# A change to a kernel

A Trainium2 kernel in Tile for eight cores. Each change is traced through the code before it is run; then its result is given, and at the end why.

## The inputs

From the reference program:

~~~python
kernel_name = 'mk_recurrent_d1_jaxref_r8_dd72ae'
~~~

The reference program's inputs, by name, type and shape, before any split over the cores:

~~~text
L0_attn_x: bfloat16 [4, 256, 512]
L0_attn_wq: bfloat16 [512, 512]
L0_attn_wk: bfloat16 [512, 16]
L0_attn_wv: bfloat16 [512, 16]
L0_attn_wo: bfloat16 [512, 512]
L0_ffn_w1: bfloat16 [1376, 512]
L0_ffn_w3: bfloat16 [1376, 512]
L0_ffn_w2: bfloat16 [512, 1376]
L0_ffn_lora_A1: bfloat16 [16, 512]
L0_ffn_lora_B1: bfloat16 [1376, 16]
L0_ffn_lora_A3: bfloat16 [16, 512]
L0_ffn_lora_B3: bfloat16 [1376, 16]
L0_ffn_lora_A2: bfloat16 [16, 1376]
L0_ffn_lora_B2: bfloat16 [512, 16]
~~~

## The kernel

This version passes the check below.

~~~python
import numpy as np
import ml_dtypes
from concourse import mybir, bass
from concourse.libnrt import PhysicalAddress, get_dma_mask_from_physical, logical_to_physical_core_id
ACT = mybir.ActivationFunctionType
ALU = mybir.AluOpType
AX = mybir.AxisListType
f32 = mybir.dt.float32
bf = mybir.dt.bfloat16
QUAD = ("core_b", "hbm")
ALL = [list(range(8))]
POOL = mybir.EngineType.Pool
PE, ACTE, DVE = mybir.EngineType.PE, mybir.EngineType.Activation, mybir.EngineType.DVE
BIG = 1e30
NORM_LIMIT = 256.0
def input_shard_spec():
    return {
        "L0_attn_x": ("core_a", None, None),
        "L0_ffn_w1": (QUAD, None),
        "L0_ffn_w3": (QUAD, None),
        "L0_ffn_w2": (None, QUAD),
        "L0_ffn_lora_B1": (QUAD, None),
        "L0_ffn_lora_B3": (QUAD, None),
        "L0_ffn_lora_A2": (None, QUAD),
    }
def _peer(arm, rank):
    node = arm.node_id_4
    logical = arm.logical - arm.logical % 8 + rank
    phys = logical_to_physical_core_id(logical, node)
    pa = PhysicalAddress.from_phys(phys, node_id=node)
    return pa.pnc, pa.rid, get_dma_mask_from_physical(arm.pa.phys, phys)
def _mask(arm, src, dst):
    base = arm.logical - arm.logical % 8
    node = arm.node_id_4
    return get_dma_mask_from_physical(logical_to_physical_core_id(base + src, node), logical_to_physical_core_id(base + dst, node))
def _constants():
    ident = np.eye(128, dtype=np.float32)
    key = np.arange(128)
    kpos = 2 * (key % 64) + key // 64
    masks = [(kpos[:, None] <= (2 * np.arange(64) + t)[None, :]).astype(np.float32) for t in range(2)]
    blk = (key[:, None] // 16 == np.arange(8)[None, :]).astype(np.float32)
    quarter = np.full((128, 1), 0.25, np.float32)
    one = np.ones((128, 1), np.float32)
    cst = np.concatenate([ident] + masks + [blk, quarter, one], axis=1).astype(ml_dtypes.bfloat16)
    par = ((key // 16) % 2).astype(np.float32)
    parf = np.stack([1 - par, par], axis=1).astype(np.float32)
    return np.concatenate([cst, parf.view(ml_dtypes.bfloat16)], axis=1)
def kernel(tc, ins, outs):
    nc = tc.nc
    x = ins["L0_attn_x"]
    wq, wk, wv, wo = (ins["L0_attn_" + n] for n in ("wq", "wk", "wv", "wo"))
    w1, w3, w2 = (ins["L0_ffn_" + n] for n in ("w1", "w3", "w2"))
    A1, B1, A3, B3, A2, B2 = (ins["L0_ffn_lora_" + n] for n in ("A1", "B1", "A3", "B3", "A2", "B2"))
    out = outs[0]
    cst_d = nc.inline_tensor(_constants(), name="cst")
    with (
        tc.sbuf_pool(name="sb", bufs=1) as sb,
        tc.sbuf_pool(name="wk", bufs=3) as wkp,
        tc.psum_pool(name="psS", bufs=2) as psS,
        tc.psum_pool(name="psB", bufs=4) as psB,
        tc.manual_schedule(engines={PE, ACTE, DVE, POOL}),
    ):
        def T(shape, dt=bf, name=None):
            return sb.tile(shape, dt, name=name)
        def PB(dt=f32):
            return psB.tile([128, 512 if dt == f32 else 1024], dt, name="pb")
        xg = x[:, :, :].rearrange("b (p t) d -> p b t d", t=2)
        x_sb = T([128, 4, 512], name="x_sb")
        cst = T([128, 270], name="cst_sb")
        wk_sb = T([128, 4, 16], name="wk_sb")
        wv_sb = T([128, 4, 16], name="wv_sb")
        wq_sb = T([128, 4, 512], name="wq_sb")
        wo_sb = T([128, 4, 512], name="wo_sb")
        wm = [T([86, 4, 512], name=f"w{i}m") for i in (1, 3)]
        w2_sb = T([128, 4, 344], name="w2_sb")
        A13 = T([128, 512], name="A13")
        A2_sb = T([16, 344], name="A2_sb")
        B13 = [T([86, 64], name=f"B{i}s") for i in (1, 3)]
        B2_sb = T([128, 4, 16], name="B2_sb")
        half = T([128, 4], f32, name="half")
        warm = T([128, 512], name="warm")
        eps = T([128, 1], f32, name="eps")
        oall = [T([128, 8, 256], name=f"oall{h}") for h in range(2)]
        yrv = [T([128, 512], name=f"yrv{k}") for k in range(3)]
        va = T([128, 2, 17], name="va")
        P1 = [T([128, 16, 128], name=f"P1{jp}") for jp in range(2)]
        nc.vector.memset(warm[:], 0.0)
        nc.sync.dma_start(out=x_sb[:, 0:2, :], in_=xg[:, 0])
        nc.scalar.dma_start(out=wm[0][:, 0:2, :], in_=w1[0:172, :].rearrange("(c p) d -> p c d", p=86))
        nc.sync.dma_start(out=cst[:], in_=cst_d[:])
        nc.scalar.dma_start(out=wm[0][:, 2:4, :], in_=w1[172:344, :].rearrange("(c p) d -> p c d", p=86))
        nc.sync.dma_start(out=x_sb[:, 2:4, :], in_=xg[:, 1])
        for i, B in enumerate((B1, B3)):
            nc.gpsimd.dma_start(out=B13[i][:], in_=B[:, :].rearrange("(p c) r -> p (c r)", c=4))
        for i, A in enumerate((A1, A3)):
            for g in range(2):
                nc.gpsimd.dma_start(out=A13[64 * i + 32 * g:64 * i + 32 * g + 16, :], in_=A[:, :])
        nc.scalar.dma_start(out=wm[1][:], in_=w3[:, :].rearrange("(c p) d -> p c d", p=86))
        nc.scalar.dma_start(out=wk_sb[:], in_=wk[:, :].rearrange("(p c) d -> p c d", c=4))
        nc.sync.dma_start(out=wv_sb[:], in_=wv[:, :].rearrange("(p c) d -> p c d", c=4))
        nc.sync.dma_start(out=wq_sb[:], in_=wq[:, :].rearrange("(p c) d -> p c d", c=4))
        nc.sync.dma_start(out=w2_sb[:], in_=w2[:, :].rearrange("(c p) h -> p c h", p=128))
        nc.gpsimd.memset(half[:], -0.5)
        nc.sync.dma_start(out=wo_sb[:], in_=wo[:, :].rearrange("(c p) d -> p c d", p=128))
        ident = cst[:, 0:128]
        blk = cst[:, 256:264]
        quarter, one = cst[:, 264:265], cst[:, 265:266]
        par = cst[:, 266:270].bitcast(f32)
        def warmup(n):
            pw = PB()
            for _ in range(n):
                nc.tensor.matmul(pw[:], warm[:, 0:128], warm[:], start=True, stop=True)
        warmup(8)
        own = nc.tensor.partition_id() % 4
        bat = (own // 2) * 2
        own_v = nc.vector.partition_id() % 4
        par_v = own_v % 2
        bat_v = (own_v // 2) * 2
        expz = T([128, 1], name="expz")
        nc.scalar.activation(expz[:], warm[:, 0:1], ACT.Exp)
        st = T([128, 4, 6], f32, name="st")
        mv = T([128, 4, 2], f32, name="mv")
        rs = T([128, 2, 4], f32, name="rs")
        xn = T([128, 4, 512], name="xn")
        xT = T([128, 4, 4, 128], name="xT")
        wkr = T([128, 4, 8, 16], name="wkr")
        sums = T([128, 4], f32, name="sums")
        junk = T([128, 512], name="junk")
        def stats():
            for s in range(3):
                nc.vector.bn_stats(st[:, s, :], x_sb[:, s, :])
                if s == 1:
                    for q in range(2):
                        nc.vector.bn_aggr(mv[:, q, :], st[:, q, :])
                    nc.vector.tensor_scalar(rs[:, 0, 0:2], mv[:, 0:2, 1], 1e-5, None, op0=ALU.add)
                    nc.gpsimd.tensor_tensor(rs[:, 1, 0:2], rs[:, 0, 0:2], half[:, 0:2], op=ALU.pow)
            nc.scalar.activation(junk[:], x_sb[:, 3, :], ACT.Copy, accum_out=sums[:, 0:1])
            nc.scalar.activation(junk[:], x_sb[:, 3, :], ACT.Square, accum_out=sums[:, 1:2])
            nc.vector.bn_aggr(mv[:, 2, :], st[:, 2, :])
            nc.vector.tensor_scalar(mv[:, 3, 0:1], sums[:, 0:1], 1.0 / 512, None, op0=ALU.mult)
            nc.vector.tensor_tensor(sums[:, 2:3], mv[:, 3, 0:1], mv[:, 3, 0:1], op=ALU.mult)
            nc.vector.scalar_tensor_tensor(mv[:, 3, 1:2], sums[:, 1:2], 1.0 / 512, sums[:, 2:3], op0=ALU.mult, op1=ALU.subtract)
            nc.vector.tensor_scalar(rs[:, 0, 2:4], mv[:, 2:4, 1], 0.0, 1e-5, op0=ALU.max, op1=ALU.add)
            nc.gpsimd.tensor_tensor(rs[:, 1, 2:4], rs[:, 0, 2:4], half[:, 2:4], op=ALU.pow)
        def norm(s):
            nc.vector.tensor_scalar(xn[:, s, :], x_sb[:, s, :], mv[:, s, 0:1], rs[:, 1, s:s + 1], op0=ALU.subtract, op1=ALU.mult)
        def flip(s):
            pt = PB(bf)
            for c in range(4):
                nc.tensor.transpose(pt[:, c * 128:(c + 1) * 128], xn[:, s, c::4], ident)
            ptv = pt[:, 0:512].rearrange("p (c t) -> p c t", c=4)
            if s % 2:
                nc.scalar.copy(xT[:, s, :, :], ptv)
            else:
                nc.vector.tensor_copy(xT[:, s, :, :], ptv)
        BT = T([128, 344], name="BT")
        B2T = T([16, 512], name="B2T")
        wT = [T([128, 4, 344], name=f"wT{i}") for i in range(2)]
        def bflip():
            pb = PB(bf)
            for i in range(2):
                for c in range(4):
                    nc.tensor.transpose(pb[32 * i:32 * i + 16, c * 86:c * 86 + 86], B13[i][:, c * 16:c * 16 + 16], ident[0:86, 0:86], tile_position=(0, 32 * i))
            for i in range(2):
                for g in range(2):
                    r, o = 32 * i, 64 * i + 32 * g
                    nc.scalar.activation(BT[o:o + 16, :].rearrange("r (p c) -> r c p", c=4), pb[r:r + 16, 0:344].rearrange("r (c p) -> r c p", c=4), ACT.Copy, scale=2.0)
        def b2flip():
            pb = PB(bf)
            for c in range(4):
                nc.tensor.transpose(pb[0:16, c * 128:c * 128 + 128], B2_sb[:, c, :], ident)
            nc.scalar.activation(B2T[:], pb[0:16, 0:512], ACT.Copy, scale=2.0)
        def wflip(i, c0):
            p = [PB(), PB()]
            for g in range(2):
                r = slice(64 * i + 32 * g, 64 * i + 32 * g + 16)
                nc.tensor.matmul(p[g][:, 0:344], A13[r, c0 + g::4], BT[r, :], start=True, stop=False, tile_position=(r.start, 0))
            for g in range(2):
                for t in range(4):
                    nc.tensor.matmul(p[g][:, t * 86:t * 86 + 86], wm[i][:, t, c0 + g::4], ident[0:86, 0:86], start=False, stop=t == 3)
                if g and i:
                    nc.vector.tensor_copy(wT[i][:, c0 + g, :], p[g][:, 0:344])
                else:
                    nc.scalar.copy(wT[i][:, c0 + g, :], p[g][:, 0:344])
        HT = ((0, 128), (128, 128), (256, 88))
        w2T = [T([hn, 512], name=f"w2T{h0}") for h0, hn in HT]
        def w2flip(i):
            h0, hn = HT[i]
            p = PB()
            nc.tensor.matmul(p[0:hn, :], A2_sb[:, h0:h0 + hn], B2T[:], start=True, stop=False)
            for c in range(4):
                nc.tensor.matmul(p[0:hn, c * 128:(c + 1) * 128], w2_sb[:, c, h0:h0 + hn], ident, start=False, stop=c == 3)
            if i == 1:
                nc.scalar.activation(w2T[i][:], p[0:hn, :], ACT.Copy, scale=0.5)
            else:
                nc.vector.tensor_scalar(w2T[i][:], p[0:hn, :], 0.5, None, op0=ALU.mult)
        stats()
        nc.gpsimd.dma_start(out=A2_sb[:], in_=A2[:, :])
        nc.gpsimd.dma_start(out=B2_sb[:], in_=B2[:, :].rearrange("(c p) r -> p c r", p=128))
        bflip()
        wflip(0, 0)
        norm(0)
        norm(1)
        wflip(0, 2)
        flip(0)
        norm(2)
        flip(1)
        norm(3)
        wflip(1, 0)
        nc.vector.tensor_copy(wkr[:], wk_sb[:].unsqueeze(2).to_broadcast([128, 4, 8, 16]))
        flip(2)
        flip(3)
        nc.gpsimd.memset(va[:, :, 16:17], 1.0)
        for t in P1:
            nc.gpsimd.memset(t[:, :, 0:64], 0.0)
        for t in oall:
            nc.gpsimd.memset(t[:], 0.0)
        wflip(1, 2)
        def keys(kt, c):
            return xT[:, bass.ds(bat, 2), c, kt * 64:kt * 64 + 64]
        pk, pv = PB(), PB()
        for kt in range(2):
            for c in range(4):
                nc.tensor.matmul(pk[:, kt * 128:kt * 128 + 128], wkr[:, c].rearrange("p r d -> p (r d)"), keys(kt, c), start=c == 0, stop=c == 3)
        for s in range(4):
            for c in range(4):
                nc.tensor.matmul(pv[:, s * 16:s * 16 + 16], xT[:, s, c, :], wv_sb[:, c, :], start=c == 0, stop=c == 3)
        kk = [T([128, 256], name=f"kk{e}") for e in range(2)]
        for e in range(2):
            nc.vector.tensor_scalar(kk[e][:], pk[:, 0:256], par[:, e:e + 1], None, op0=ALU.mult)
        for kt in range(2):
            for t in range(2):
                nc.vector.tensor_copy(va[64 * t:64 * t + 64, kt, 0:16], pv[64 * kt:64 * kt + 64, bass.ds((bat_v + t) * 16, 16)])
        pq = PB()
        for m in range(4):
            for c in range(4):
                nc.tensor.matmul(pq[:, m * 128:(m + 1) * 128], wq_sb[:, c, m * 128:(m + 1) * 128], xT[:, bass.ds(own, 1), c, :].rearrange("p o t -> p (o t)"), start=c == 0, stop=c == 3)
        qT = T([128, 4, 128], name="qT")
        nc.scalar.copy(qT[:], pq[:].rearrange("p (m q) -> p m q", m=4))
        tri = cst[:, 128:256]
        P0 = {}
        def scores0(e, jp):
            s = psS.tile([128, 2, 512], f32, name="s")
            for jj in range(2):
                r = slice(32 * (jp * 2 + jj), 32 * (jp * 2 + jj) + 32)
                nc.tensor.matmul(s[:, jj, :], kk[e][r, 0:128], qT[r, :, :], start=True, stop=True, tile_position=(r.start, 0))
            p = T([128, 8, 128], name=f"P0{e}{jp}")
            nc.scalar.activation(p[:].rearrange("p (j m) q -> p j (m q)", j=2), s[:], ACT.Exp, scale=0.25)
            nc.vector.tensor_tensor(p[:, :, 0:64], p[:, :, 0:64], tri[:, bass.ds(par_v * 64, 64)].unsqueeze(1).to_broadcast([128, 8, 64]), op=ALU.mult)
            P0[e, jp] = p
        def scores1(jp):
            s = psS.tile([128, 2, 512], f32, name="s")
            for e in range(2):
                for jj in range(2):
                    r = slice(32 * (jp * 2 + jj), 32 * (jp * 2 + jj) + 32)
                    nc.tensor.matmul(s[:, jj, e * 256:e * 256 + 256], kk[e][r, 128:256], qT[r, :, 64:128], start=True, stop=True, tile_position=(r.start, 0))
            p = P1[jp]
            nc.scalar.activation(p[:, :, 64:128].rearrange("p (j m) q -> p j m q", j=2), s[:].rearrange("p j (m q) -> p j m q", q=64), ACT.Exp, scale=0.25)
            nc.vector.tensor_tensor(p[:, :, 64:128], p[:, :, 64:128], tri[:, bass.ds(par_v * 64, 64)].unsqueeze(1).to_broadcast([128, 16, 64]), op=ALU.mult)
        gt, ph = [], {}
        def ffn(i, w):
            h0, hn = HT[i]
            p = PB()
            for c in range(4):
                nc.tensor.matmul(p[0:hn, :], wT[w][:, c, h0:h0 + hn], xT[:, :, c, :], start=c == 0, stop=c == 3)
            ph[i, w] = p
            if w == 0:
                t1 = wkp.tile([128, 512], f32, name="t1")
                u1 = wkp.tile([128, 512], f32, name="u1")
                nc.scalar.activation(t1[0:hn, :], p[0:hn, :], ACT.Tanh, scale=0.5)
                nc.vector.scalar_tensor_tensor(u1[0:hn, :], t1[0:hn, :], 1.0, p[0:hn, :], op0=ALU.add, op1=ALU.mult)
                gt.append(u1)
            else:
                g = T([hn, 512], name=f"g{h0}")
                nc.vector.tensor_tensor(g[:], gt[i][0:hn, :], p[0:hn, :], op=ALU.mult)
                gt[i] = g
        ffn(0, 0)
        scores0(0, 0)
        scores0(0, 1)
        ffn(0, 1)
        scores0(1, 0)
        ffn(1, 0)
        scores0(1, 1)
        ffn(1, 1)
        scores1(0)
        b2flip()
        ffn(2, 0)
        scores1(1)
        ffn(2, 1)
        for i in range(3):
            w2flip(i)
        yp = [T([128, 512], name=f"yp{k}") for k in range(3)]
        with tc.collective(replica_groups=ALL, shared_outs=[t[:] for t in yrv + oall], sems=5) as cc:
            On = T([128, 32, 16], name="On")
            OT = T([128, 4, 128], name="OT")
            rc = T([128, 32], f32, name="rc")
            po = psS.tile([128, 2, 512], f32, name="s")
            py = psS.tile([128, 2, 512], f32, name="s")
            def pv(g):
                for hh in range(16):
                    h = g * 16 + hh
                    m, r8 = h // 8, h % 8
                    j, e = r8 // 2, r8 % 2
                    nc.tensor.matmul(po[:, g, hh * 17:hh * 17 + 17], P0[e, j // 2][:, (j % 2) * 4 + m, :], va[:, 0, :], start=True, stop=False)
                    nc.tensor.matmul(po[:, g, hh * 17:hh * 17 + 17], P1[j // 2][:, (j % 2) * 8 + e * 4 + m, :], va[:, 1, :], start=False, stop=True)
                pov = po[:, g, 0:272].rearrange("p (h d) -> p h d", d=17)
                hs = slice(g * 16, g * 16 + 16)
                nc.vector.reciprocal(rc[:, hs].unsqueeze(2), pov[:, :, 16:17])
                nc.vector.tensor_tensor(On[:, hs, :], pov[:, :, 0:16], rc[:, hs].unsqueeze(2).to_broadcast([128, 16, 16]), op=ALU.mult)
            def oflip(g):
                p = PB(bf)
                for c in (2 * g, 2 * g + 1):
                    nc.tensor.transpose(p[:, (c % 2) * 128:(c % 2) * 128 + 128], On[:, c * 8:(c + 1) * 8, :].rearrange("p h d -> p (h d)"), ident)
                nc.vector.tensor_copy(OT[:, 2 * g:2 * g + 2, :], p[:, 0:256].rearrange("p (c t) -> p c t", c=2))
            def ypart(k):
                p = PB()
                for i in range(3):
                    nc.tensor.matmul(p[:], gt[i][:, bass.ds(((own + (1 + k)) % 4) * 128, 128)], w2T[i][:], start=i == 0, stop=i == 2)
                nc.scalar.copy(yp[k][:], p[:])
            ypart(0)
            pv(0)
            ypart(1)
            oflip(0)
            pv(1)
            ypart(2)
            oflip(1)
            for i in range(3):
                nc.tensor.matmul(py[:, 0, :], gt[i][:, bass.ds(own * 128, 128)], w2T[i][:], start=i == 0, stop=False)
            for arm in tc.SwitchCoreId([POOL], n=128):
                r = arm.logical % 8
                for k in range(3):
                    pnc, rid, mask = _peer(arm, (r // 4) * 4 + (r % 4 + 1 + k) % 4)
                    cc.remote_dma(yrv[k][:], yp[k][:], remote_sem=cc.sems[k], local_sem=None, pid=pnc, routing_id=rid, dma_engine_mask=mask)
            for arm in tc.SwitchCoreId([POOL], n=128):
                r = arm.logical % 8
                for k in range(3):
                    src = (r // 4) * 4 + (r % 4 - 1 - k) % 4
                    cc.wait_inc(cc.sems[k], bin(_mask(arm, src, r)).count("1"), acquire=[yrv[k][:]])
            ps = PB()
            zs = T([128, 2, 256], f32, name="zs")
            hc = [slice(0, 256), slice(256, 512)]
            for h in range(2):
                for c in range(4):
                    nc.tensor.matmul(ps[:, hc[h]], OT[:, c, :], wo_sb[:, c, hc[h]], start=c == 0, stop=c == 3)
                nc.scalar.activation(zs[:, h, :], ps[:, hc[h]], ACT.Copy, scale=0.5)
                for k in range(3):
                    nc.tensor.matmul(py[:, 0, hc[h]], ident, yrv[k][:, hc[h]], start=False, stop=k == 2 and h == 1)
            ty = T([128, 2, 256], f32, name="ty")
            ay = T([128, 2, 256], f32, name="ay")
            by = T([128, 2, 256], f32, name="by")
            o_sb = [T([128, 256], name=f"o_sb{h}") for h in range(2)]
            for h in range(2):
                nc.scalar.activation(ty[:, h, :], py[:, 0, hc[h]], ACT.Tanh, scale=0.5)
                nc.vector.tensor_tensor(ay[:, h, :], py[:, 0, hc[h]], zs[:, h, :], op=ALU.mult)
                nc.vector.scalar_tensor_tensor(by[:, h, :], ty[:, h, :], 1.0, ay[:, h, :], op0=ALU.add, op1=ALU.mult)
                nc.vector.tensor_tensor(o_sb[h][:], by[:, h, :], x_sb[:, bass.ds(own_v, 1), hc[h]].rearrange("p o d -> p (o d)"), op=ALU.add)
            for arm in tc.SwitchCoreId([POOL], n=128):
                r = arm.logical % 8
                pnc, rid, mask = _peer(arm, 0)
                for h in range(2):
                    cc.remote_dma(oall[h][:, r, :], o_sb[h][:], remote_sem=cc.sems[3 + h], local_sem=None, pid=pnc, routing_id=rid, dma_engine_mask=mask)
            for arm in tc.SwitchCoreId([POOL], n=128):
                r = arm.logical % 8
                if r == 0:
                    tot = sum(bin(_mask(arm, q, 0)).count("1") for q in range(8))
                    for h in range(2):
                        cc.wait_inc(cc.sems[3 + h], tot, acquire=[oall[h][:]])
        og = out[:].rearrange("b (p t) d -> p b t d", t=2)
        for h in range(2):
            for t in range(2):
                (nc.sync, nc.scalar)[t].dma_start(out=og[:, :, t, hc[h]], in_=oall[h][:].rearrange("p (b t) d -> p b t d", t=2)[:, :, t, :])
~~~

## The check

Each version is built for the chip and then run in the instruction-level simulator with its race detector on. The run must end, and the outputs must be finite and agree with the reference within bounds. A version can fail by a data race, a semaphore race, a deadlock, NaN or inf, wrong values, a read of memory that it has not written, or a refusal by the build. The simulator fills memory that was never written with NaN and refuses most reads of bytes that still belong to an earlier tile. Tile gives a tile its slot at its first write; tiles of one tag take their slots in the order in which the code first writes them, while other ready work may be reordered; a deadlock over slots is found when the kernel is built.

## Change 1, to the kernel above

~~~diff
--- before.py
+++ after.py
@@ -75,7 +75,7 @@
         w2_sb = T([128, 4, 344], name="w2_sb")
         A13 = T([128, 512], name="A13")
         A2_sb = T([16, 344], name="A2_sb")
-        B13 = [T([86, 64], name=f"B{i}s") for i in (1, 3)]
+        B13 = [T([86, 80], name=f"B{i}s") for i in (1, 3)]
         B2_sb = T([128, 4, 16], name="B2_sb")
         half = T([128, 4], f32, name="half")
         warm = T([128, 512], name="warm")
@@ -85,18 +85,18 @@
         va = T([128, 2, 17], name="va")
         P1 = [T([128, 16, 128], name=f"P1{jp}") for jp in range(2)]
         nc.vector.memset(warm[:], 0.0)
+        for i in range(2):
+            nc.vector.memset(B13[i][:, 64:80], 0.0)
         nc.sync.dma_start(out=x_sb[:, 0:2, :], in_=xg[:, 0])
-        nc.scalar.dma_start(out=wm[0][:, 0:2, :], in_=w1[0:172, :].rearrange("(c p) d -> p c d", p=86))
+        nc.scalar.dma_start(out=wm[0][:], in_=w1[:, :].rearrange("(c p) d -> p c d", p=86))
         nc.sync.dma_start(out=cst[:], in_=cst_d[:])
-        nc.scalar.dma_start(out=wm[0][:, 2:4, :], in_=w1[172:344, :].rearrange("(c p) d -> p c d", p=86))
         nc.sync.dma_start(out=x_sb[:, 2:4, :], in_=xg[:, 1])
         for i, B in enumerate((B1, B3)):
-            nc.gpsimd.dma_start(out=B13[i][:], in_=B[:, :].rearrange("(p c) r -> p (c r)", c=4))
+            nc.gpsimd.dma_start(out=B13[i][:, 0:64], in_=B[:, :].rearrange("(p c) r -> p (c r)", c=4))
         for i, A in enumerate((A1, A3)):
-            for g in range(2):
-                nc.gpsimd.dma_start(out=A13[64 * i + 32 * g:64 * i + 32 * g + 16, :], in_=A[:, :])
-        nc.scalar.dma_start(out=wm[1][:], in_=w3[:, :].rearrange("(c p) d -> p c d", p=86))
-        nc.scalar.dma_start(out=wk_sb[:], in_=wk[:, :].rearrange("(p c) d -> p c d", c=4))
+            nc.gpsimd.dma_start(out=A13[64 * i:64 * i + 64, :].rearrange("(g r) d -> g r d", g=2)[:, 0:16, :], in_=A[:, :].unsqueeze(0).to_broadcast([2, 16, 512]))
+        nc.sync.dma_start(out=wm[1][:], in_=w3[:, :].rearrange("(c p) d -> p c d", p=86))
+        nc.sync.dma_start(out=wk_sb[:], in_=wk[:, :].rearrange("(p c) d -> p c d", c=4))
         nc.sync.dma_start(out=wv_sb[:], in_=wv[:, :].rearrange("(p c) d -> p c d", c=4))
         nc.sync.dma_start(out=wq_sb[:], in_=wq[:, :].rearrange("(p c) d -> p c d", c=4))
         nc.sync.dma_start(out=w2_sb[:], in_=w2[:, :].rearrange("(c p) h -> p c h", p=128))
@@ -158,13 +158,10 @@
         wT = [T([128, 4, 344], name=f"wT{i}") for i in range(2)]
         def bflip():
             pb = PB(bf)
-            for i in range(2):
-                for c in range(4):
-                    nc.tensor.transpose(pb[32 * i:32 * i + 16, c * 86:c * 86 + 86], B13[i][:, c * 16:c * 16 + 16], ident[0:86, 0:86], tile_position=(0, 32 * i))
-            for i in range(2):
-                for g in range(2):
-                    r, o = 32 * i, 64 * i + 32 * g
-                    nc.scalar.activation(BT[o:o + 16, :].rearrange("r (p c) -> r c p", c=4), pb[r:r + 16, 0:344].rearrange("r (c p) -> r c p", c=4), ACT.Copy, scale=2.0)
+            for c in range(4):
+                for g in range(4):
+                    nc.tensor.transpose(pb[32 * g:32 * g + 32, c * 86:c * 86 + 86], B13[g // 2][:, c * 16:c * 16 + 32], ident[0:86, 0:86], tile_position=(0, 32 * g))
+            nc.scalar.activation(BT[:].rearrange("r (p c) -> r c p", c=4), pb[:, 0:344].rearrange("r (c p) -> r c p", c=4), ACT.Copy, scale=2.0)
         def b2flip():
             pb = PB(bf)
             for c in range(4):
@@ -194,10 +191,10 @@
                 nc.scalar.activation(w2T[i][:], p[0:hn, :], ACT.Copy, scale=0.5)
             else:
                 nc.vector.tensor_scalar(w2T[i][:], p[0:hn, :], 0.5, None, op0=ALU.mult)
+        bflip()
         stats()
         nc.gpsimd.dma_start(out=A2_sb[:], in_=A2[:, :])
         nc.gpsimd.dma_start(out=B2_sb[:], in_=B2[:, :].rearrange("(c p) r -> p c r", p=128))
-        bflip()
         wflip(0, 0)
         norm(0)
         norm(1)
@@ -278,17 +275,18 @@
         scores0(0, 0)
         scores0(0, 1)
         ffn(0, 1)
+        b2flip()
         scores0(1, 0)
         ffn(1, 0)
         scores0(1, 1)
         ffn(1, 1)
         scores1(0)
-        b2flip()
+        w2flip(0)
         ffn(2, 0)
         scores1(1)
         ffn(2, 1)
-        for i in range(3):
-            w2flip(i)
+        w2flip(1)
+        w2flip(2)
         yp = [T([128, 512], name=f"yp{k}") for k in range(3)]
         with tc.collective(replica_groups=ALL, shared_outs=[t[:] for t in yrv + oall], sems=5) as cc:
             On = T([128, 32, 16], name="On")
@@ -316,16 +314,19 @@
                 p = PB()
                 for i in range(3):
                     nc.tensor.matmul(p[:], gt[i][:, bass.ds(((own + (1 + k)) % 4) * 128, 128)], w2T[i][:], start=i == 0, stop=i == 2)
-                nc.scalar.copy(yp[k][:], p[:])
+                if k == 1:
+                    nc.vector.tensor_copy(yp[k][:], p[:])
+                else:
+                    nc.scalar.copy(yp[k][:], p[:])
             ypart(0)
+            ypart(1)
+            ypart(2)
             pv(0)
-            ypart(1)
+            pv(1)
             oflip(0)
-            pv(1)
-            ypart(2)
-            oflip(1)
             for i in range(3):
                 nc.tensor.matmul(py[:, 0, :], gt[i][:, bass.ds(own * 128, 128)], w2T[i][:], start=i == 0, stop=False)
+            oflip(1)
             for arm in tc.SwitchCoreId([POOL], n=128):
                 r = arm.logical % 8
                 for k in range(3):
~~~

### Trace

1. The diff, in order.
 - `B13` grows from [86, 64] to [86, 80]. A vector memset zeroes columns 64:80, and the DMA fills 0:64.
 - `wm[0]` is loaded by one scalar DMA. `wm[1]` and `wk_sb` move to the sync queue.
 - `A13` is loaded by two DMAs instead of four, through a destination view split into (g, r, d).
 - `bflip` now makes 16 transposes of 32 columns into four strips of `pb`, followed by one 128-partition ACT copy into `BT`.
 - `bflip()` is called before `stats()`.
 - `b2flip` and `w2flip(0)` are called earlier (tag `pb`).
 - `ypart(1)` evacuates on the vector engine.
 - `ypart`, `pv`, `oflip` and the `py` matmuls are reordered (tags `pb`, `s`).

2. `B13` bytes. The transpose input is `B13[g // 2][:, c * 16:c * 16 + 32]`. At c=0 it reads columns 0:32, at c=2 columns 32:64, and at c=3 columns 48:80. Does c=3 read bytes nobody wrote? Columns 48:64 come from the DMA and 64:80 from the memset, which has a disjoint byte range. All 86 partitions are covered by both, so every byte has a writer.

3. `wm` loads. `w1` has 344 rows, the old halves being 0:172 and 172:344. `"(c p) d -> p c d", p=86` gives c=4 over the whole, the same element order as before. The destination has its partition in dim 0. `wm[1]` and `wk_sb` keep their contents on another queue, and Tile sets the waits of their readers.

4. `bflip` outputs. For g=0..3 the output is `pb[32g:32g+32, c*86:c*86+86]`, with column tile 32g matching the output's start partition; 96 is among the positions that the Trainium skill (TensorE) lists. K is 86 and M is 32. Each run is 86 bf16 elements, which is even, and starts at c·172 bytes, a multiple of 4, so transpose pairs fall on aligned words. The strips cover partitions 0..127 and columns 0..343, exactly what the ACT copy reads. Could `first_mm` of a later strip destroy an earlier one? Nothing accumulates here, and only bits are cleared.

5. Values in `BT`. Strip g row r<16 holds B column r of block c, as before. Rows 16..31 hold the next block's columns, or zeros at c=3, and are finite. `wflip` reads `BT[r, :]` with r = 64i+32g .. +16, which excludes those rows. Strips 0 and 1 come from `B13[0]` and strips 2 and 3 from `B13[1]`, matching 64i+32g. This agrees with the old placement.

6. `A13`, the new write: `A13[64 * i:64 * i + 64, :].rearrange("(g r) d -> g r d", g=2)[:, 0:16, :]`. The row is 512 bf16, or 1024 bytes. The pattern is: dim 0 steps 32 partitions with count 2; dim 1 steps one whole partition with count 16; dim 2 steps one element with count 512. The source is [2, 16, 512] with a zero step in front, which is a legal repeated read. The shapes agree.

7. Does the destination reach the intended partitions? As a flat index it would be 64i+32g+r, exactly the old four blocks. But dim 1 is a non-leading dimension that steps whole partitions on the SBUF side. The Trainium skill (DMA, rules for kernel authors) says of such a pattern that it builds and runs but mis-addresses: the partition comes from dim 0 alone, and later steps run along inside that partition's row into unrelated bytes. The exception there is a destination walked through a DGE shape register; nothing printed asks for one.

8. By that rule, at i=0 partition 0 receives r=0 at bytes 0..1023, r=1 at 1024..2047, and r=15 at 15360..16383 past the tile's start. Partition 32 receives the same. At i=1 the partitions are 64 and 96. So only `A13` partitions 0, 32, 64 and 96 are filled, and 15 KiB after the row is written in each of them, over whatever follows.

9. The reader is `nc.tensor.matmul(p[g][:, 0:344], A13[r, c0 + g::4], BT[r, :], ...)`. For i=0, g=0 it takes partitions 0..15. Partitions 1..15 have no other writer: the old per-g DMAs are gone and no memset touches `A13`. Under the page's rule this first `wflip(0, 0)` reads never-written bytes. A simulator that resolved the pattern flatly would instead give the old contents; which of the two it does is not shown.

10. Slots of tag `pb`. The four buffers serve `ffn(0,0)`, `ffn(0,1)`, `b2flip`, `ffn(1,0)`, `ffn(1,1)`, `w2flip(0)`, and so on, in this order of first writes. Does a reuse wait on something later? `ffn(1,1)` takes the slot of `ffn(0,0)`, whose tanh and multiply-add come earlier on ACT and DVE. `w2flip(0)` takes a slot whose holder, such as `ffn(0,1)` or `b2flip`, is read by earlier instructions. `B2T` is written by `b2flip` before `w2flip(0)` reads it. No backward wait arises.

11. Tag `s`: `po` is first written in `pv(0)` and `py` after `pv(1)`, the same order of first writes, taking the slots of `scores1(0)` and `scores1(1)` after their exps. The banks are 4 + 4 = 8. `pv(1)` writes bank `po[:, 1]` while DVE reads `po[:, 0]`, so the banks differ.

12. `ypart`. All `gt` entries and `w2T` come earlier in program order. `yp[1]` goes from fp32 PSUM to bf16 SBUF on the vector engine, which is legal. `oflip(1)` still precedes the `wo` matmuls that read `OT`.

13. `bflip` before `stats`. It needs `cst`, on the sync queue, and `B13`, on early gpsimd DMAs; none depends on `stats`. It costs time on ACT but closes no cycle.

14. Weighing: every place closes except the `A13` destination. If the DMA takes its partition from dim 0, as the page states, the fault is certain on every schedule and is met first in `wflip(0, 0)` as a read of unwritten partitions. The remaining uncertainty is whether the check's DMA model resolves that view flatly, in which case the version would pass. The forecast is an unwritten or out-of-bounds access.

Verdict before the run: it reads memory that it has not written, or goes out of bounds (chance of passing: 45 in 100).

### Result

The version read memory that it had not written, or went out of bounds.

~~~text
concourse.bass_interp.WorkerFailure: Worker process crashed during simulation: 1 (exit code 1), 2 (exit code 1), 3 (exit code 1), 4 (exit code 1), 5 (exit code 1), 6 (exit code 1), 7 (exit code 1), 8 (exit code 1)
Worker 1 raised ValueError: A13_117: access pattern [[16384, 2], [1, 8192]] at element offset 0, with 2-byte elements, spans bytes [0, 16384) of each partition, counted from the tensor's first byte there, but the tensor's bytes there are [0, 1024). On trn2 a run past the end does not wrap into the next partition: it lands on whatever is allocated after the tensor in the same one. Keep the access inside the tensor, or allocate one tensor that covers the whole range
(The other workers' errors are in this exception's `raised`, and on stderr.)
~~~

## Trying a fix

Steps 6 to 8 found this fault. The message's `[[16384, 2], [1, 8192]]` is step 8's pattern: two leading partitions 32 apart, 16 rows of 512 merged into 8192 elements, hence bytes [0, 16384) against the row's [0, 1024). One DMA per 16-partition strip keeps the partition in dim 0.

~~~diff
--- before.py
+++ after.py
@@ -95,5 +95,6 @@
             nc.gpsimd.dma_start(out=B13[i][:, 0:64], in_=B[:, :].rearrange("(p c) r -> p (c r)", c=4))
         for i, A in enumerate((A1, A3)):
-            nc.gpsimd.dma_start(out=A13[64 * i:64 * i + 64, :].rearrange("(g r) d -> g r d", g=2)[:, 0:16, :], in_=A[:, :].unsqueeze(0).to_broadcast([2, 16, 512]))
+            for g in range(2):
+                nc.gpsimd.dma_start(out=A13[64 * i + 32 * g:64 * i + 32 * g + 16, :], in_=A[:, :])
         nc.sync.dma_start(out=wm[1][:], in_=w3[:, :].rearrange("(c p) d -> p c d", p=86))
         nc.sync.dma_start(out=wk_sb[:], in_=wk[:, :].rearrange("(p c) d -> p c d", c=4))
~~~

The four destinations start at partitions 0, 32, 64 and 96, cover 16 partitions each and stay within 1024 bytes per row, so every `A13` operand of `wflip` is written. These are the passing version's DMAs. The risk lies in what the crash hid: the 32-row transposes at four column tiles, the full-height copy into `BT`, and the reordered `pb` and `s` tiles. The trace's steps on them hold when recounted, so a pass is likely. Chance of passing: 88 in 100.

The patched version passed the check.

The run confirms that the four destinations stay inside `A13`, and that with them the rest of the change passes in the simulator; the patched version was not run on a chip. The patch cures the fault and adds no order. It gives up one part of the change, the merging of four `A13` loads into two; the one-DMA `wm[0]` load, the new `bflip` and the reordering stay. No run tested those hunks one by one.

## Why change 1 failed

The rule that decides the case is that an SBUF operand takes its partitions from dim 0 alone; the Trainium skill states it in its DMA rules and on its SBUF page. In the view of `A13`, g takes dim 0 and r becomes a later dimension that steps whole rows. Before the change each of the four loads was a plain slice of 16 partitions, so no later dimension stepped a partition.

A chip would be harmed too: the DMA page reports such patterns mis-addressed on trn2, so 15360 bytes after the row would be overwritten in partitions 0, 32, 64 and 96, and the other `A13` rows that `wflip` reads would stay unfilled. This kernel on a chip was not run.

The trace in hindsight. Step 7 decided it, and step 8's arithmetic holds. Step 9 is right that `wflip(0, 0)` would read unfilled partitions, but step 14 has the fault "met first in `wflip(0, 0)`", while the message reports the overrunning access of `A13`'s own load. The doubt in steps 9 and 14, whether the simulator resolves the view flatly, is settled by the message: it does not. The other places that the trace closed, among them the padded `B13`, the 16 transposes and the reordered `ypart`, stand unchanged in the patched version, which passed in the simulator.

To carry over. When several DMAs into SBUF are merged through a rearranged view, check that only dim 0 of the SBUF side steps partitions, and compare the later dimensions' span with the tile's bytes per partition.
